# A change to a kernel

A Trainium2 kernel in raw Bass. Each change is traced through the code before it is run; then its result is given, and at the end why.

## The inputs

The reference program's inputs, by name, type and shape:

~~~text
x: float32 [12500, 64]
src: int32 [212500]
dst: int32 [212500]
edge_attr_32: float32 [212500, 32]
L0_gnn_Wq: float32 [64, 128]
L0_gnn_bq: float32 [128]
L0_gnn_Wk: float32 [64, 128]
L0_gnn_bk: float32 [128]
L0_gnn_Wv: float32 [64, 128]
L0_gnn_bv: float32 [128]
L0_gnn_We: float32 [32, 128]
L0_gnn_Wp: float32 [128, 64]
L0_gnn_bp: float32 [64]
L0_gnn_ln1_g: float32 [64]
L0_gnn_ln1_b: float32 [64]
L0_gnn_ln2_g: float32 [64]
L0_gnn_ln2_b: float32 [64]
L0_gnn_W1: float32 [64, 64]
L0_gnn_b1: float32 [64]
L0_gnn_W2: float32 [64, 64]
L0_gnn_b2: float32 [64]
~~~

## The kernel

This version passes the check below. Parts that the changes do not touch are left out, as marked.

~~~python
import numpy as np
import concourse.bass as bass
from concourse import mybir
from contextlib import ExitStack
F32 = mybir.dt.float32
I32 = mybir.dt.int32
ALU = mybir.AluOpType
ACT = mybir.ActivationFunctionType
X_AXIS = mybir.AxisListType.X
ENG = mybir.EngineType
N, C = 12500, 64
E, CE = 212500, 32
H = 2
Z = C + CE + 1
P = 128
NP, NT = 125, 100
T = 128
K = 32
G = 8
NG = K // G
CHUNKS = -(-E // (K * T))
TILES = CHUNKS * K
JB = TILES // P
PRE = 128
PADDED = PRE + TILES * T + T
LAST_TILES, LAST_ROWS = divmod(E - (TILES - G) * T, T)
R = H * K
NARROW, WIDE = 32, 128
BATCH = 256 // NARROW
SPAN = BATCH // 2 * NARROW
NW = N + WIDE
BIG = 1e30
EPS = 1e-5
PARTS, PT = 4, 25
OT = 4
OGROUPS = NT // OT
FULL_P = 112
def gnn_kernel(nc, x, src, dst, edge_attr, Wq, bq, Wk, bk, Wv, bv, We, Wp, bp,
               ln1_g, ln1_b, ln2_g, ln2_b, W1, b1, W2, b2, out):
    ctx = ExitStack()
    with ctx:
        ctx.enter_context(nc.allow_non_contiguous_dma(reason="weight vectors as columns, tile ends"))
        def sb(name, shape, dt=F32):
            return ctx.enter_context(nc.sbuf_tensor(name, shape, dt))
        def sem(name):
            return ctx.enter_context(nc.semaphore(name))
        table = nc.dram_tensor("table", [N, C], F32).ap()
        h_rows = nc.dram_tensor("h_rows", [N, C], F32).ap()
        dst_pad = nc.dram_tensor("dst_pad", [1, PADDED], I32).ap()
        dst_rows = nc.dram_tensor("dst_rows", [TILES, T], F32).ap()
        src_cols = nc.dram_tensor("src_cols", [P, TILES], I32).ap()
        rel_cols = nc.dram_tensor("rel_cols", [P, TILES], F32).ap()
# ... lines 53 to 81 left out
        def early(rows_, n):
            taken[0] += n
            return zT_flat[0:rows_, taken[0] - n:taken[0]]
# ... lines 85 to 106 left out
        keys = sb("keys", [1, 2, 2 * K + 2], I32)
        keys_b = sb("keys_b", [1, 2 * K + 2], I32)
# ... lines 109 to 127 left out
        banks = [ctx.enter_context(nc.psum_tensor(f"bank{i}", [P, 512], F32)) for i in range(8)]
# ... lines 129 to 133 left out
        def node_dma(eng, to, frm, signal):
            eng.dma_start(to[0:FULL_P], frm[0:FULL_P]).then_inc(signal, 16)
            eng.dma_start(to[FULL_P:NP], frm[FULL_P:NP]).then_inc(signal, 16)
# ... lines 137 to 159 left out
        SEGS = 5
# ... lines 161 to 163 left out
        with nc.Block() as block:
            @block.sync
            def _(sp):
                for p in range(PARTS):
                    node_dma(sp, xs[:, p * PT:(p + 1) * PT, :], x_v[:, p * PT:(p + 1) * PT, :], x_in[p])
                for p in range(PARTS):
                    cut = slice(p * PT, (p + 1) * PT)
                    sp.wait_ge(h_ready, p + 1)
                    node_dma(sp, h_v[:, cut, :], hs[:, cut, :], table_out)
                    sp.wait_ge(*((hn_ready, p + 1) if p < PARTS - 1 else (hn_last, 1)))
                    node_dma(sp, table_v[:, cut, :], hn[:, cut, :], table_out)
                sp.wait_ge(table_out, PARTS * 64)
            @block.scalar
            def _(act):
# ... lines 178 to 188 left out
                for w, to in ((Wq, wq), (Wk, wk), (Wv, wv), (We, we)):
                    act.dma_start(to[:, :], w).then_inc(weights_in, 16)
                for i, b in enumerate((bq, bk, bv)):
                    act.dma_start(bias[:, i, :], b.rearrange("(a n) -> a n", a=1)).then_inc(weights_in, 16)
                for i, b in enumerate((ln1_g, ln1_b, ln2_g, ln2_b, b1)):
                    act.dma_start(cols[:, i:i + 1], b.rearrange("(n a) -> n a", a=1)).then_inc(weights_in, 16)
                act.dma_start(wp[:, :, :], Wp.rearrange("(h c) o -> c h o", h=H)).then_inc(weights_in, 16)
                act.dma_start(w1[:, :], W1).then_inc(weights_in, 16)
                act.dma_start(w2[:, :], W2).then_inc(weights_in, 16)
                for i, b in enumerate((bp, b2)):
                    act.dma_start(rows[:, i, :], b.rearrange("(a n) -> a n", a=1).broadcast_to([P, C])).then_inc(weights_in, 16)
                act.wait_ge(edges_in, 96)
# ... lines 201 to 207 left out
                def ln_work(s, p):
                    cut = slice(p * PT, (p + 1) * PT)
                    act.wait_ge(ln_dve, ln_at[s, p])
                    if s == 0 and p > 0:
                        act.wait_ge(pool_ln, p)
                    if s in (0, 2):
                        nc.scalar.activation(hn[:, cut, :], xs[:, cut, :], ACT.Square).then_inc(ln_act, 1)
                    else:
                        st = stat[0:NP, 2 * (s // 2) + 1, cut]
                        nc.scalar.activation(st, st, ACT.Sqrt, bias=eps_col[0:NP, :], scale=1.0 / C).then_inc(ln_act, 1)
                done = 0
                act.wait_ge(ids_pad, 4)
                for i, (s, p) in enumerate(act_order):
                    ln_work(s, p)
                    if i % 2 == 1 and done < 8:
# ... lines 223 to 257 left out
                def final(p):
                    cut = slice(p * PT, (p + 1) * PT)
                    pool.wait_ge(inv_ok, p + 1)
                    nc.gpsimd.tensor_tensor(hn[:, cut, :], xs[:, cut, :],
                                            stat[0:NP, 5, cut].unsqueeze(2).broadcast_to([NP, PT, C]), ALU.mult)\
                      .then_inc(hn_ready, 1)
# ... lines 264 to 272 left out
            def _(pe):
                pe.wait_ge(ident_ok, 3)
                for which, lst in enumerate((src_f, dst_f)):
                    pe.wait_ge(ids_f, 2 - which)
                    for q in range(4):
# ... lines 278 to 293 left out
            def _(dve):
                chain = [0]
                def link(ins):
                    chain[0] += 1
                    ins.then_inc(dve_a, 1)
                    dve.wait_ge(dve_a, chain[0])
# ... lines 300 to 302 left out
                def centre(frm, st, cut):
                    link(nc.vector.tensor_reduce(st, frm[:, cut, :], X_AXIS, ALU.add))
                    link(nc.vector.tensor_scalar(st, st, 1.0 / C, None, ALU.mult))
                    nc.vector.tensor_tensor(xs[:, cut, :], frm[:, cut, :], st.unsqueeze(2).broadcast_to([NP, PT, C]),
                                            ALU.subtract).then_inc(ln_dve, 1)
                def segment(s, p):
                    cut = slice(p * PT, (p + 1) * PT)
                    if s == 0:
                        dve.wait_ge(x_in[p], 32)
                        if p == 0:
                            centre(xs, stat[0:NP, 0, cut], cut)
                        else:
                            link(nc.vector.tensor_reduce(stat[0:NP, 0, cut], xs[:, cut, :], X_AXIS, ALU.add))
                            nc.vector.tensor_scalar(stat[0:NP, 0, cut], stat[0:NP, 0, cut], 1.0 / C, None, ALU.mult)\
                              .then_inc(mean_ready, 1)
                            dve.wait_ge(mean_ready, p)
# ... lines 319 to 323 left out
                    elif s == 2:
# ... lines 325 to 327 left out
                        nc.vector.scalar_tensor_tensor(hs[:, cut, :], xs[:, cut, :], 0.0,
                                                       inv.unsqueeze(2).broadcast_to([NP, PT, C]),
                                                       ALU.max, ALU.mult).then_inc(h_ready, 1)
                        dve.wait_ge(h_ready, p + 1)
                        centre(hs, stat[0:NP, 2, cut], cut)
                    else:
                        dve.wait_ge(ln_act, ln_at[3, p])
                        inv = stat[0:NP, 5, cut]
                        if p < PARTS - 1:
                            nc.vector.reciprocal(inv, stat[0:NP, 3, cut]).then_inc(inv_ok, 1)
                        else:
                            link(nc.vector.reciprocal(inv, stat[0:NP, 3, cut]))
                            nc.vector.tensor_tensor(hn[:, cut, :], xs[:, cut, :], inv.unsqueeze(2).broadcast_to([NP, PT, C]),
# ... lines 341 to 344 left out
                B = TILES // 4
# ... lines 346 to 351 left out
                for q in range(4):
                    v = rel_t[:, q * B:(q + 1) * B]
                    link(nc.vector.tensor_tensor(v, v, banks[q][:, 0:B], ALU.subtract))
                nc.vector.tensor_reduce(flag[:, 0:1], rel_p, X_AXIS, ALU.max).then_inc(fl_dve, 1)
                dve.wait_ge(fl_pe, 1)
                link(nc.vector.tensor_reduce(flag_row[0:1, 0:1], banks[4][0:1, 0:P], X_AXIS, ALU.max))
                nc.vector.tensor_scalar(flag_row[0:1, 1:2], flag_row[0:1, 0:1], float(NARROW - 1), None, ALU.is_le)\
                  .then_inc(fl_dve, 1)
                dve.wait_ge(fl_dve, 2)
# ... lines 361 to 385 left out
        drop_ready = sem("drop_ready")
        dve_b = sem("dve_b")
        scan_done = sem("scan_done")
        passed = {nc.tensor: sem("pe_passed"), nc.gpsimd: sem("pool_passed")}
        def wait_apart(eng, signal, value):
            eng.wait_ge(signal, value)
            eng.sem_inc(passed[eng if eng in passed else (nc.tensor if eng.engine == ENG.PE else nc.gpsimd)], 1)
        def slot(par, g):
            return par * NG + g
        def over_chunks(eng, first, body, last):
            c = first
            if c % 2:
                body(c, 1, c // 2)
                c += 1
            pairs = (last - c) // 2
            with eng.Fori(c // 2, c // 2 + pairs) as i:
                body(i * 2, 0, i)
                body(i * 2 + 1, 1, i)
            if c + 2 * pairs < last:
                body(last - 1, (last - 1) % 2, (last - 1) // 2)
        def edge_phase(W, TB, span=None):
            BT = 256 // W
            NB = K // BT
            PB = BT // TB
            ZB = min(4, BT)
            HB = BT // ZB
            UN = H * (span or PB * W)
            def windows(eng, keys_ap, b, n=PB):
                first = 1 + 2 * b * BT
                _, v = nc.values_load_multi_w_load_instructions(
                    keys_ap[0:1, first:first + 2 * TB * (n - 1) + 1:2 * TB], engines=(eng,), min_val=0, max_val=N,
                    skip_runtime_bounds_check_because="dst is a node or the padding's node N")
                return v
            before = {b: [b - 2] for b in range(2, NB)}
            after = {NB - 1: [NB - 2, NB - 1]}
            if NB == 4:
                before, after = {2: [0], 3: [2]}, {2: [1], 3: [3]}
            def offset(v, w):
                return nc.s_assert_within(v[w] - v[0], 0, span - W,
                                          skip_runtime_bounds_check_because="every pair of tiles fits a window on this path")
            def pe_scores(pe, c, par, half, b, v):
                if not (isinstance(c, int) and c == 0 and b == 0):
                    pe.wait_ge(uw_sb, c * NB + b)
                width = span or W
                for w, first in enumerate(v):
                    for h in range(H):
                        last = nc.tensor.matmul(uw_ps[0:Z, (w * H + h) * width:(w * H + h + 1) * width], amat[:, h, :],
                                                hnT[:, bass.ds(first, width)], start=True, stop=True)
                last.then_inc(uw_ready, 1)
                if b * BT % G == 0:
                    g = b * BT // G
                    pe.wait_ge(gathered[slot(par, g)], half * (16 * G) + 16 * G)
                    extra = 16 if isinstance(c, int) and c == CHUNKS - 1 and g == NG - 1 else 0
                    pe.wait_ge(attrs_in[slot(par, g)], half * 16 + 16 + extra)
                for j in range(HB):
                    bank = (b * HB + j) % 2
                    if not (isinstance(c, int) and c == 0 and b * HB + j < 2):
                        pe.wait_ge(zt_sb, c * (NB * HB) + (b * HB + j - 1))
                    for i in range(ZB):
                        k = par * K + b * BT + j * ZB + i
                        last = nc.tensor.transpose(zt_ps[bank][0:Z, i * T:(i + 1) * T], z[:, k, :], ident[:, :])
                    last.then_inc(zt_ready, 1)
            def pe_scores_end(pe, c, par, half, b):
                cut = [uwin[:, w * H * W:(w + 1) * H * W] for w in range(PB)]
                if span:
                    v = windows(ENG.PE, keys[:, par, :], b)
                    cut = [uwin[:, 0:H * span].rearrange("z (h n) -> z h n", h=H)
                           [:, :, bass.ds(offset(v, w) if w else 0, W)]
                           for w in range(PB)]
                pe.wait_ge(uw_sb, c * NB + (b + 1))
                if not (isinstance(c, int) and c == 0 and b < 2):
                    pe.wait_ge(sc_read, c * NB + (b - 1))
                for j in range(HB):
                    pe.wait_ge(zt_sb, c * (NB * HB) + (b * HB + j + 1))
                    for i in range(ZB):
                        t = j * ZB + i
                        w = t // TB
                        last = nc.tensor.matmul(sc_ps[b % 2][:, t * H * W:(t + 1) * H * W],
                                                zT[:, b % 2, t * T:(t + 1) * T],
                                                cut[w], start=True, stop=True)
                last.then_inc(sc_ready, 1)
            def pe_sums(pe, c, par, b):
                pe.wait_ge(wmat_ready, c * NB + (b + 1))
                if not (isinstance(c, int) and c == 0 and b < 2):
                    pe.wait_ge(acc_added, c * (NB * PB) + (b - 1) * PB)
                for t in range(BT):
                    w = t // TB
                    last = nc.tensor.matmul(ag_ps[b % 2][0:Z, w * H * W:(w + 1) * H * W], z[:, par * K + b * BT + t, :],
                                            wmat[:, b % 2, t * H * W:(t + 1) * H * W],
                                            start=(t % TB == 0), stop=(t % TB == TB - 1))
                last.then_inc(tiles_summed, BT)
            def pe_alphas(pe, c):
                wait_apart(pe, alpha_ready, c * NB + NB)
                if not (isinstance(c, int) and c == 0):
                    wait_apart(pe, wexp_ready, c)
                nc.tensor.transpose(sn_ps[0:R, 0:T], alpha[:, :, :].rearrange("p h k -> p (h k)"), ident[:, :])\
                  .then_inc(alphaT_ready, 1)
            def pe_ends(pe, c):
                wait_apart(pe, top_ready, c + 1)
                ends = sn_ps[0:1, T:2 * T].rearrange("a (r two) -> a r two", two=2)
                nc.tensor.transpose(ends[:, :, 0], top[:, 0:1], ident[0:R, 0:R])
                nc.tensor.transpose(ends[:, :, 1], top[:, T - 1:T], ident[0:R, 0:R]).then_inc(ends_ready, 1)
            def pe_chunk_maxima(pe, c):
                wait_apart(pe, ends_top, c * H + H)
                rows_v = top_ends[:, :, :].rearrange("a h (k two) -> a (h k) two", two=2)
                for j in range(2):
                    last = nc.tensor.matmul(sn_ps[0:R, 2 * T + j:2 * T + j + 1], rows_v[:, :, j], ones[0:1, 0:1],
                                            start=True, stop=True)
                last.then_inc(ends_cols, 1)
                pe.wait_ge(fade_ready, c + 1)
                nc.tensor.matmul(sn_ps[0:Z, 2 * T + 2:2 * T + 4], ones[0:1, 0:Z], fade[0:1, :], start=True, stop=True)\
                  .then_inc(fade_ps, 1)
            def pe_log_weights(pe, c):
                wait_apart(pe, logw_ready, c + 1)
                nc.tensor.transpose(sn_ps[:, 2 * T + R:2 * T + 2 * R], top2[:, :], ident[0:R, 0:R]).then_inc(logwT, 1)
            def pe_step(pe, c, par, half, sums=True):
                wait_apart(pe, meta_in[par], half * 64 + 64)
                n = 1 if span else PB
                v = windows(ENG.PE, keys[:, par, :], 0, n)
                for b in range(NB):
                    pe_scores(pe, c, par, half, b, v)
                    if sums and b == 0:
                        pe_alphas(pe, c - 1)
                    if sums and b == 1:
                        pe_chunk_maxima(pe, c - 1)
                    if sums:
                        for k in before.get(b, ()):
                            pe_sums(pe, c - 1, 1 - par, k)
                    if b + 1 < NB:
                        v = windows(ENG.PE, keys[:, par, :], b + 1, n)
                    pe_scores_end(pe, c, par, half, b)
                    if sums and b == 0:
                        pe_ends(pe, c - 1)
                    if sums and b == 1:
                        pe_log_weights(pe, c - 1)
                    if sums and b != NB - 1:
                        for k in after.get(b, ()):
                            pe_sums(pe, c - 1, 1 - par, k)
                if sums:
                    for k in after[NB - 1]:
                        pe_sums(pe, c - 1, 1 - par, k)
            def tensor(pe):
                pe_step(pe, 0, 0, 0, sums=False)
                over_chunks(pe, 1, lambda c, par, half: pe_step(pe, c, par, half), CHUNKS - 1)
                pe_step(pe, CHUNKS - 1, 1, CHUNKS // 2 - 1)
                pe_alphas(pe, CHUNKS - 1)
                pe_ends(pe, CHUNKS - 1)
                pe_chunk_maxima(pe, CHUNKS - 1)
                pe_log_weights(pe, CHUNKS - 1)
                for b in range(NB):
                    pe_sums(pe, CHUNKS - 1, 1, b)
            def act_fade(act, c):
                act.wait_ge(drop_ready, c + 1)
                nc.scalar.activation(fade[:, :], drop[:, :], ACT.Exp).then_inc(fade_ready, 1)
            def act_weights(act, c):
                act.wait_ge(logwT, c + 1)
                if not (isinstance(c, int) and c == 0):
                    act.wait_ge(wmat_ready, c * NB)
                nc.scalar.activation(wexp[:, :, :].rearrange("p h k -> p (h k)"), sn_ps[:, 2 * T + R:2 * T + 2 * R],
                                     ACT.Exp).then_inc(wexp_ready, 1)
            def act_step(act, c, par, half, sums=True):
                for b in range(NB):
                    act.wait_ge(uw_ready, c * NB + (b + 1))
                    if not (isinstance(c, int) and c == 0 and b == 0):
                        act.wait_ge(sc_ready, c * NB + b)
                    nc.scalar.activation(uwin[:, 0:UN], uw_ps[0:Z, 0:UN], ACT.Copy).then_inc(uw_sb, 1)
                    for j in range(HB):
                        act.wait_ge(zt_ready, c * (NB * HB) + (b * HB + j + 1))
                        nc.scalar.activation(zT[:, b % 2, j * ZB * T:(j + 1) * ZB * T], zt_ps[(b * HB + j) % 2][0:Z, 0:ZB * T],
                                             ACT.Copy).then_inc(zt_sb, 1)
                    if sums and b == 1:
                        act_fade(act, c - 1)
                        act_weights(act, c - 1)
            def scalar(act):
                act_step(act, 0, 0, 0, sums=False)
                over_chunks(act, 1, lambda c, par, half: act_step(act, c, par, half), CHUNKS)
                act_fade(act, CHUNKS - 1)
                act_weights(act, CHUNKS - 1)
            IN_SUMS, IN_SCORES, IN_SCAN = NB, NB, 14
            per_step = IN_SUMS + IN_SCORES + IN_SCAN
            class Own:
                def __init__(self, dve, start):
                    self.dve, self.start, self.n = dve, start, 0
                def link(self, ins):
                    self.n += 1
                    ins.then_inc(dve_b, 1)
                    self.dve.wait_ge(dve_b, self.start + self.n)
            def dve_pick(own, offsets, b):
                own.link(nc.vector.tensor_tensor(
                    pick[:, :].rearrange("p (t w) -> p t w", w=W),
                    iota[:, 0:W].unsqueeze(1).broadcast_to([P, BT, W]),
                    offsets[:, b * BT:(b + 1) * BT].unsqueeze(2).broadcast_to([P, BT, W]), ALU.is_equal))
            def picked():
                return pick[:, :].rearrange("p (t w) -> p t w", w=W).unsqueeze(2).broadcast_to([P, BT, H, W])
            def four(ap):
                return ap.rearrange("p (t h w) -> p t h w", h=H, w=W)
            def dve_weights(dve, own, c, b):
                dve_pick(own, rel_b[:, :], b)
                if b == 0:
                    dve.wait_ge(wexp_ready, c + 1)
                if not (isinstance(c, int) and c == 0 and b < 2):
                    dve.wait_ge(tiles_summed, c * K + (b - 1) * BT)
                w = wexp[:, :, b * BT:(b + 1) * BT].rearrange("p h t -> p t h").unsqueeze(3).broadcast_to([P, BT, H, W])
                nc.vector.tensor_tensor(four(wmat[:, b % 2, :]), picked(), w, ALU.mult).then_inc(wmat_ready, 1)
                dve.wait_ge(wmat_ready, c * NB + (b + 1))
            def dve_add(dve, c, b, v):
                dve.wait_ge(tiles_summed, c * K + (b + 1) * BT)
                for w in range(PB):
                    if not (isinstance(c, int) and c == 0 and b + w == 0):
                        dve.wait_ge(acc_added, c * (NB * PB) + (b * PB + w))
                    a = acc[0:Z, :, bass.ds(v[w], W)]
                    nc.vector.tensor_tensor(a, a, ag_ps[b % 2][0:Z, w * H * W:(w + 1) * H * W]
                                            .rearrange("p (h w) -> p h w", h=H), ALU.add).then_inc(acc_added, 1)
            def dve_scores(dve, own, c, par, half, b):
                if b == 0:
                    dve.wait_ge(meta_in[par], half * 64 + 64)
                dve_pick(own, rel[:, par, :], b)
                dve.wait_ge(sc_ready, c * NB + (b + 1))
                if not (isinstance(c, int) and c == 0 and b == 0):
                    dve.wait_ge(alpha_ready, c * NB + b)
                nc.vector.tensor_tensor(four(prod[:, :]), four(sc_ps[b % 2][:, :]), picked(), ALU.mult).then_inc(sc_read, 1)
                dve.wait_ge(sc_read, c * NB + (b + 1))
                if b == 0 and not (isinstance(c, int) and c == 0):
                    dve.wait_ge(alphaT_ready, c)
                nc.vector.tensor_reduce(alpha[:, :, b * BT:(b + 1) * BT].rearrange("p h t -> p t h"),
                                        four(prod[:, :]), X_AXIS, ALU.add).then_inc(alpha_ready, 1)
            def dve_tile_maxima(dve, own, c, par):
                d = drow[:, par, :]
                kk = keys[:, par, :]
                own.link(nc.vector.tensor_tensor(keep[:, 1:T], d[:, 1:T], d[:, 0:T - 1], ALU.is_equal))
                own.link(nc.vector.tensor_scalar(keep[:, 1:T], keep[:, 1:T], 2 * BIG, -BIG, ALU.mult, ALU.add))
                own.link(nc.vector.tensor_tensor(keep2[:, 0:2 * K], kk[:, 1:2 * K + 1], kk[:, 0:2 * K], ALU.is_equal))
                own.link(nc.vector.tensor_scalar(keep2[:, 0:2 * K], keep2[:, 0:2 * K], 2 * BIG, -BIG, ALU.mult, ALU.add))
                dve.wait_ge(alphaT_ready, c + 1)
                own.link(nc.vector.tensor_tensor_scan(far[:, :], keep[:, 0:T], sn_ps[0:R, 0:T], -BIG, ALU.min, ALU.max))
                nc.vector.tensor_tensor_scan(top[:, T - 1::-1], keep[:, T:0:-1], far[:, T - 1::-1], -BIG, ALU.min, ALU.max)\
                  .then_inc(top_ready, 1)
            def dve_chunk_maxima(dve, own, c, par):
                dve.wait_ge(ends_ready, c + 1)
                for h in range(H):
                    ins = nc.vector.tensor_tensor_scan(fwd2[:, h, :], keep2[:, 0:2 * K], sn_ps[0:1, T + h * 2 * K:T + (h + 1) * 2 * K],
                                                       carry[:, h:h + 1], ALU.min, ALU.max)
                    own.link(ins)
                for h in range(H):
                    nc.vector.tensor_tensor_scan(top_ends[:, h, ::-1], keep2[:, 2 * K:0:-1], fwd2[:, h, ::-1], -BIG,
                                                 ALU.min, ALU.max).then_inc(ends_top, 1)
                dve.wait_ge(ends_top, c * H + H)
                own.link(nc.vector.scalar_tensor_tensor(gone[:, :], top_ends[:, :, 0], keep2[0:1, 0:1], carry[:, :], ALU.min, ALU.max))
                nc.vector.tensor_tensor(drop[:, :], carry[:, :], gone[:, :], ALU.subtract).then_inc(drop_ready, 1)
                dve.wait_ge(drop_ready, c + 1)
                own.link(nc.vector.tensor_copy(carry[:, :], top_ends[:, :, 2 * K - 1]))
            def dve_log_weights(dve, own, c, par):
                d = drow[:, par, :]
                kk = keys[:, par, :]
                nc.vector.memset(spare[:, :], 0.0)
                _, open_node = nc.values_load_multi_w_load_instructions(
                    kk[0:1, 0:1], engines=(ENG.DVE,), min_val=0, max_val=N,
                    skip_runtime_bounds_check_because="dst is a node or the padding's node N")
                own.link(nc.vector.tensor_scalar(far[:, :], d, d[:, 0:1], -BIG, ALU.not_equal, ALU.mult))
                dve.wait_ge(ends_cols, c + 1)
                dve.wait_ge(fade_ps, c + 1)
                own.link(nc.vector.scalar_tensor_tensor(top2[:, :], far[:, :], sn_ps[0:R, 2 * T:2 * T + 1], top[:, :], ALU.add, ALU.max))
                own.link(nc.vector.tensor_scalar(far[:, :], d, d[:, T - 1:T], -BIG, ALU.not_equal, ALU.mult))
                own.link(nc.vector.scalar_tensor_tensor(top[:, :], far[:, :], sn_ps[0:R, 2 * T + 1:2 * T + 2], top2[:, :], ALU.add, ALU.max))
                if isinstance(c, int) and c == 0:
                    dve.wait_ge(acc_zero, 1)
                else:
                    dve.wait_ge(acc_added, c * (NB * PB))
                node = acc[0:Z, :, bass.ds(open_node[0], 1)]
                own.link(nc.vector.tensor_tensor(node, node, sn_ps[0:Z, 2 * T + 2:2 * T + 4].unsqueeze(2), ALU.mult))
                nc.vector.tensor_tensor(top2[:, :], sn_ps[0:R, 0:T], top[:, :], ALU.subtract).then_inc(logw_ready, 1)
                nc.vector.tensor_copy(rel_b[:, :], rel[:, par, :])
                nc.vector.tensor_copy(keys_b[:, :], kk).then_inc(scan_done, 1)
                dve.wait_ge(scan_done, c + 1)
            def dve_summed(dve, own, c, k, behind=lambda: None):
                dve.wait_ge(scan_done, c + 1)
                nc.vector.memset(spare[:, :], 0.0)
                v = windows(ENG.DVE, keys_b[:, :], k)
                behind()
                dve_add(dve, c, k, v)
                if k + 2 < NB:
                    dve_weights(dve, own, c, k + 2)
            def dve_step(dve, c, par, half, sums=True):
                own = Own(dve, (c - 1) * per_step + IN_SCORES if sums else 0)
                if sums:
                    dve_tile_maxima(dve, own, c - 1, 1 - par)
                for b in range(NB):
                    if sums:
                        for k in before.get(b, ()):
                            dve_summed(dve, own, c - 1, k)
                    dve_scores_b = lambda b=b: dve_scores(dve, own, c, par, half, b)
                    later = after.get(b, ()) if sums else ()
                    if not later:
                        dve_scores_b()
                    for j, k in enumerate(later):
                        dve_summed(dve, own, c - 1, k, dve_scores_b if j == 0 else lambda: None)
                    if sums and b == 0:
                        dve_chunk_maxima(dve, own, c - 1, 1 - par)
                        dve_log_weights(dve, own, c - 1, 1 - par)
                    if sums and b == 1:
                        dve_weights(dve, own, c - 1, 0)
                        dve_weights(dve, own, c - 1, 1)
                assert own.n == (per_step if sums else IN_SCORES), own.n
            def vector(dve):
                dve_step(dve, 0, 0, 0, sums=False)
                over_chunks(dve, 1, lambda c, par, half: dve_step(dve, c, par, half), CHUNKS)
                own = Own(dve, (CHUNKS - 1) * per_step + IN_SCORES)
                dve_tile_maxima(dve, own, CHUNKS - 1, (CHUNKS - 1) % 2)
                dve_chunk_maxima(dve, own, CHUNKS - 1, (CHUNKS - 1) % 2)
                dve_log_weights(dve, own, CHUNKS - 1, (CHUNKS - 1) % 2)
                dve_weights(dve, own, CHUNKS - 1, 0)
                dve_weights(dve, own, CHUNKS - 1, 1)
                for b in range(NB):
                    dve_summed(dve, own, CHUNKS - 1, b)
                dve.wait_ge(acc_added, CHUNKS * NB * PB)
            return tensor, scalar, vector
        narrow_phase = edge_phase(NARROW, 2, SPAN)
        wide_phase = edge_phase(WIDE, 1)
        def either(engine, builder, which):
            _, v = nc.values_load_multi_w_load_instructions(narrow_i[0:1, 0:1], engines=(engine,), min_val=0, max_val=1,
                                                            skip_runtime_bounds_check_because="a comparison's result")
            with builder.If(v[0] > 0):
                narrow_phase[which](builder)
            with builder.Else():
                wide_phase[which](builder)
        with nc.Block() as block:
            @block.gpsimd
            def _(pool):
                def gather(c, par, half):
                    for g in range(NG):
                        if g == 0:
                            wait_apart(pool, idx_in[par], half * 16 + 16)
                        if not (isinstance(c, int) and c < 2):
                            wait_apart(pool, tiles_summed, (c - 2) * K + (g + 1) * G)
                        for k in range(g * G, (g + 1) * G):
                            pool.indirect_dma_start(z[:, par * K + k, 0:C], None, table,
                                                    bass.IndirectOffsetOnAxis(ap=idx[:, par, k:k + 1], axis=0))\
                                .then_inc(gathered[slot(par, g)], 16)
# ... lines 724 to 727 left out
            def _(sp):
                def attrs(c, par, g):
                    cols_ = z[:, par * K + g * G:par * K + (g + 1) * G, C:C + CE]
                    first = (c * NG + g) * G * T
                    sp.dma_start(cols_, edge_attr[bass.ds(first, G * T), :].rearrange("(k p) f -> p k f", p=T))\
                      .then_inc(attrs_in[slot(par, g)], 16)
                def loads(c, par, half, last=False):
                    early = isinstance(c, int) and c < 2
                    if not early:
                        for g in range(NG):
                            sp.wait_ge(gathered[slot(par, g)], half * (16 * G))
                    sp.dma_start(idx[:, par, :], src_cols[:, bass.ds(c * K, K)]).then_inc(idx_in[par], 16)
                    if not early:
                        sp.wait_ge(scan_done, c - 1)
                    sp.dma_start(rel[:, par, :], rel_cols[:, bass.ds(c * K, K)]).then_inc(meta_in[par], 16)
                    ends = dst_pad[0, bass.ds(c * (K * T) + (PRE - 1), (K + 1) * T)].rearrange("(k e) -> k e", e=T)[:, 0:2]
                    sp.dma_start(keys[:, par, :].rearrange("a (k two) -> a k two", two=2), ends.unsqueeze(0))\
                      .then_inc(meta_in[par], 16)
                    for h in range(H):
                        sp.dma_start(drow[h * K:(h + 1) * K, par, :], dst_rows[bass.ds(c * K, K), :]).then_inc(meta_in[par], 16)
                    for g in range(NG):
                        if not early:
                            sp.wait_ge(tiles_summed, (c - 2) * K + (g + 1) * G)
                        if last and g == NG - 1:
# ... lines 752 to 755 left out
                            sp.dma_start(z[0:LAST_ROWS, k0 + LAST_TILES, C:C + CE], edge_attr[e0 + LAST_TILES * T:E, :])\
                              .then_inc(attrs_in[slot(par, g)], 16)
                        else:
                            attrs(c, par, g)
                loads(0, 0, 0)
                loads(1, 1, 0)
                over_chunks(sp, 2, lambda c, par, half: loads(c, par, half), CHUNKS - 2)
                loads(CHUNKS - 2, 0, CHUNKS // 2 - 1)
                loads(CHUNKS - 1, 1, CHUNKS // 2 - 1, last=True)
            @block.tensor
            def _(pe):
# ... lines 767 to 773 left out
                uz, uh = unit[:, 0:Z], unit[:, Z:Z + C + 1]
                for i, (w, last_row) in enumerate(((wq, 0), (wk, 1), (wv, 2))):
                    n = C + 1 if i == 0 else Z
                    for h in range(H):
                        o = banks[3 + i][0:C, h * 128:h * 128 + n]
                        hc = slice(h * C, (h + 1) * C)
                        nc.tensor.matmul(o, w[:, hc], spread_q[:, :] if i == 0 else spread[:, :], start=True, stop=False)
                        if i:
                            nc.tensor.matmul(o, we[:, hc], spread_e[:, :], start=False, stop=False)
                        last = nc.tensor.matmul(o, bias[:, i, hc], uh if i == 0 else uz, start=False, stop=True)
                    last.then_inc(w_pe, 1)
                pe.wait_ge(w_act, 3)
# ... lines 786 to 795 left out
                pe.wait_ge(z_ones, 1)
                either(ENG.PE, pe, 0)
            @block.scalar
            def _(act):
                def columns(q):
                    act.wait_ge(hn_t, q + 1)
                    v = hnT[0:C, 0:N].rearrange("c (p t) -> c t p", t=NT)[:, q * OT:(q + 1) * OT, :]
                    nc.scalar.activation(v, zt_ps[q % 2][0:C, 0:OT * NP].rearrange("c (t p) -> c t p", p=NP), ACT.Copy)\
                      .then_inc(hn_c, 1)
                for q in range(NT // OT):
                    columns(q)
                for i, (w, n) in enumerate(((wqT, C + 1), (wkT, Z), (wvT, Z))):
                    act.wait_ge(w_pe, i + 1)
                    nc.scalar.activation(w[:, :, :], banks[3 + i][0:C, 0:256].rearrange("c (h n) -> c h n", h=H)[:, :, 0:n],
# ... lines 810 to 814 left out
                nc.scalar.activation(vmat[:, :, 0:C], banks[7][0:Z, 0:256].rearrange("c (h n) -> c h n", h=H)[:, :, 0:C],
                                     ACT.Copy).then_inc(w_act, 1)
                either(ENG.Activation, act, 1)
            @block.vector
            def _(dve):
                k = [0]
                def link(ins):
                    k[0] += 1
                    ins.then_inc(w_late, 1)
                    dve.wait_ge(w_late, k[0])
                nc.vector.memset(z[:, :, Z - 1:Z], 1.0).then_inc(z_ones, 1)
                link(nc.vector.memset(spread[:, :], 0.0))
                g, b = cols[:, 0:1], cols[:, 1:2]
                link(nc.vector.tensor_scalar(spread[:, 0:C], ident[0:C, 0:C], g, None, ALU.mult))
                link(nc.vector.tensor_copy(spread[:, Z - 1:Z], b))
                link(nc.vector.tensor_scalar(spread_q[:, 0:C], ident[0:C, 0:C], g, None, ALU.mult))
                link(nc.vector.tensor_copy(spread_q[:, C:C + 1], b))
                link(nc.vector.tensor_copy(spread_e[:, C:C + CE], ident[0:CE, 0:CE]))
# ... lines 833 to 840 left out
                link(nc.vector.tensor_tensor(b1c[:, :], banks[2][0:C, 0:1], cols[:, 4:5], ALU.add))
                nc.vector.tensor_scalar(w1[:, :], w1[:, :], cols[:, 2:3], None, ALU.mult).then_inc(w_dve, 1)
                dve.wait_ge(w_dve, 2)
                dve.wait_ge(hn_c, NT // OT)
                nc.vector.memset(acc[0:Z, :, :], 0.0).then_inc(acc_zero, 1)
                either(ENG.DVE, dve, 2)
        at = [0]
        def room(n, shape_to, np_=NP):
            v = zflat[0:np_, at[0]:at[0] + n]
            at[0] += n
            return v.rearrange(*shape_to[0:1], **shape_to[1])
        tc_ = ("p (t c) -> p t c", dict(c=C))
        GS = OT * C
# ... lines 854 to 870 left out
        def of(v, g, n=1):
            return v[:, bass.ds(g * OT, n * OT)]
# ... lines 873 to 882 left out
        LINKS = 6
        LAG = 3
        def there(g):
            return not isinstance(g, int) or 0 <= g < OGROUPS
        def slots(eng, slot):
            def one(g):
                b = g - LAG
                slot(g, g % 2, b, b % 2, (b - 1) // 2, g // 2 if g % 2 == 0 and g < OGROUPS else None)
            peeled = LAG + 4
            for g in range(peeled):
                one(g)
            with eng.Fori((peeled - LAG) // 2, OGROUPS // 2 - 2) as i:
                slot(i * 2 + LAG, 1, i * 2, 0, i - 1, None)
                slot(i * 2 + (LAG + 1), 0, i * 2 + 1, 1, i, i + 2)
            for g in range(OGROUPS - 2, OGROUPS + LAG + 1):
                one(g)
        with nc.Block() as block:
            @block.sync
            def _(sp):
                def load(g, s):
                    for v, to in ((h_v, hb[s]), (x_v, xb[s])):
                        node_dma(sp, to, v[:, bass.ds(g * OT, OT), :], hx_in[s])
                def store(g, s):
                    sp.wait_ge(fin_ready, g + 1)
                    node_dma(sp, out_v[:, bass.ds(g * OT, OT), :], fin[s], out_done[s])
                def following(g, s):
                    sp.wait_ge(ox_ready, g - 1)
                    load(g, s)
                BEHIND = LAG + 1
# ... lines 912 to 925 left out
            def _(act):
                def pack(g, s):
                    if not isinstance(g, int) or g > 1:
                        act.wait_ge(pr_ready, g - 1)
                    v = acc[0:Z, :, 0:N].rearrange("z h (p t) -> z h t p", t=NT)[:, :, bass.ds(g * OT, OT), :]
                    for h in range(H):
                        nc.scalar.activation(st[s][:, h], v[:, h], ACT.Copy).then_inc(st_ready, 1)
                def slot(g, s, b, z, half, e):
                    if there(b):
                        act.wait_ge(oT_ps, b + 1)
                        nc.scalar.activation(oT[z], banks[4][0:C, 0:OT * NP], ACT.Copy).then_inc(oT_sb, 1)
                    if there(g + 1):
                        pack(g + 1, 1 - s)
                    if there(g):
                        act.wait_ge(oc_ready, g + 1)
                        nc.scalar.activation(osq[s], of(oc, g), ACT.Square).then_inc(sq_ready, 1)
                    if e is not None:
                        act.wait_ge(var_ready, g + 1)
                        n = 1 if isinstance(e, int) and e == 0 else 2
                        v = of(var, g - (n - 1), n)
                        nc.scalar.activation(v, v, ACT.Sqrt, bias=eps_col[0:NP, :], scale=1.0 / C).then_inc(sd_ready, 1)
                    if there(b):
                        act.wait_ge(hid_ps, b + 1)
                        nc.scalar.activation(hT[z], banks[5][0:C, 0:OT * NP], ACT.Gelu, bias=b1c[:, :]).then_inc(hid_sb, 1)
# ... lines 950 to 953 left out
                def body(g, s, i):
                    pool.wait_ge(hx_in[s], i * 64 + 64)
                    nc.gpsimd.tensor_tensor(hb[s], hb[s], rows[0:NP, 0, :].unsqueeze(1).broadcast_to([NP, OT, C]), ALU.add)\
                      .then_inc(hbp_ready, 1)
                    nc.gpsimd.tensor_tensor(xb[s], xb[s], rows[0:NP, 1, :].unsqueeze(1).broadcast_to([NP, OT, C]), ALU.add)\
                      .then_inc(xb_ready, 1)
                    pool.wait_ge(o_ready, g + 1)
                    pool.wait_ge(xb_ready, g + 1)
                    nc.gpsimd.tensor_tensor(of(ob, g), oo[s], xb[s], ALU.add).then_inc(ox_ready, 1)
# ... lines 963 to 969 left out
            def _(pe):
                def project(g, s):
                    pe.wait_ge(st_ready, g * H + H)
                    if not (isinstance(g, int) and g < 2):
                        pe.wait_ge(pr_read, g * H - H)
                    for h in range(H):
                        for t in range(OT):
                            last = nc.tensor.matmul(banks[2 * s + h][0:NP, t * (C + 1):(t + 1) * (C + 1)], st[s][:, h, t, :], vmat[:, h, :],
                                                    start=True, stop=True)
                    last.then_inc(pr_ready, 1)
                def turn(b, s):
                    wait_apart(pe, norm_ready, b + 1)
                    if not (isinstance(b, int) and b == 0):
                        wait_apart(pe, oT_sb, b)
                    for t in range(OT):
                        last = nc.tensor.transpose(banks[4][0:C, t * NP:(t + 1) * NP], on[s][:, t, :], ident[0:NP, 0:NP])
                    last.then_inc(oT_ps, 1)
                def second(b, s):
                    pe.wait_ge(hid_sb, b + 1)
                    if not (isinstance(b, int) and b < 2):
                        pe.wait_ge(fin_ready, b - 1)
                    for t in range(OT):
                        last = nc.tensor.matmul(banks[6 + s][0:NP, t * C:(t + 1) * C], hT[s][:, t * NP:(t + 1) * NP], w2[:, :],
                                                start=True, stop=True)
                    last.then_inc(y_ps, 1)
                def first(b, s):
                    wait_apart(pe, oT_sb, b + 1)
                    if not (isinstance(b, int) and b == 0):
                        wait_apart(pe, hid_sb, b)
                    nc.tensor.matmul(banks[5][0:C, 0:OT * NP], w1[:, :], oT[s], start=True, stop=True).then_inc(hid_ps, 1)
                def slot(g, s, b, z, half, e):
                    if there(g):
                        project(g, s)
                    if there(b):
                        turn(b, z)
                    if there(b - 1):
                        second(b - 1, 1 - z)
                    if there(b):
                        first(b, z)
                slots(pe, slot)
            @block.vector
            def _(dve):
                def centre(g, s):
                    n = [0]
                    def link(ins):
                        n[0] += 1
                        ins.then_inc(dve_c, 1)
                        dve.wait_ge(dve_c, g * LINKS + n[0])
# ... lines 1018 to 1037 left out
                def variance(g, s):
                    dve.wait_ge(sq_ready, g + 1)
                    nc.vector.tensor_reduce(of(var, g), osq[s], X_AXIS, ALU.add).then_inc(var_ready, 1)
                def end_round(e, g):
                    n = 1 if isinstance(e, int) and e == 0 else 2
                    dve.wait_ge(sd_ready, e + 1)
                    nc.vector.memset(spare[:, :], 0.0)
                    v = of(var, g - (n - 1), n)
                    nc.vector.reciprocal(v, v).then_inc(inv_ready, 1)
                    dve.wait_ge(inv_ready, e + 1)
                def normalise(b, s):
                    if not (isinstance(b, int) and b < 2):
                        dve.wait_ge(oT_ps, b - 1)
                    nc.vector.tensor_tensor(on[s], of(oc, b), of(var, b).unsqueeze(2).broadcast_to([NP, OT, C]), ALU.mult)\
                      .then_inc(norm_ready, 1)
                def finish(b, s, half):
                    dve.wait_ge(y_ps, b + 1)
                    dve.wait_ge(ox_ready, b + 1)
                    if not isinstance(b, int) or b > 1:
                        dve.wait_ge(out_done[s], half * 32)
                    nc.vector.tensor_tensor(fin[s], banks[6 + s][0:NP, 0:OT * C].rearrange("p (t c) -> p t c", c=C), of(ob, b),
                                            ALU.add).then_inc(fin_ready, 1)
                def slot(g, s, b, z, half, e):
                    if there(g):
                        centre(g, s)
                    if there(b - 1):
                        finish(b - 1, 1 - z, half)
                    if there(g):
                        variance(g, s)
                    if e is not None:
                        end_round(e, g)
                    if there(b + 1):
                        normalise(b + 1, 1 - z)
                slots(dve, slot)
    return nc
_INS = ["x", "src", "dst", "edge_attr_32"] + [
    "L0_gnn_" + n for n in ("Wq", "bq", "Wk", "bk", "Wv", "bv", "We", "Wp", "bp", "ln1_g", "ln1_b", "ln2_g", "ln2_b",
                            "W1", "b1", "W2", "b2")]
def kernel(**inputs):
    import concourse.bacc as _bacc
    from concourse.bass_utils import run_bass_kernel_spmd as _run
    nc = _bacc.Bacc("TRN2", target_bir_lowering=False, num_devices=1)
    arrays, args = {}, []
    for name in _INS:
        a = np.ascontiguousarray(inputs[name])
        arrays[f"in_{name}"] = a
        args.append(nc.dram_tensor(f"in_{name}", a.shape, mybir.dt.from_np(a.dtype), kind="ExternalInput").ap())
    out = nc.dram_tensor("out_0", (N, C), F32, kind="ExternalOutput").ap()
    gnn_kernel(nc, *args, out)
    return _run(nc, [arrays], core_ids=[0]).results[0]["out_0"]
~~~

## The check

Each version is built for the chip and then run in the instruction-level simulator with its race detector on. The run must end, and the outputs must be finite and agree with the reference within bounds. A version can fail by a data race, a semaphore race, a deadlock, NaN or inf, wrong values, a read of memory that it has not written, or a refusal by the build. The simulator fills memory that was never written with NaN and refuses most reads of bytes that still belong to an earlier tile.

## Change 1, to the kernel above

~~~diff
--- before.py
+++ after.py
@@ -416,14 +416,11 @@
                     keys_ap[0:1, first:first + 2 * TB * (n - 1) + 1:2 * TB], engines=(eng,), min_val=0, max_val=N,
                     skip_runtime_bounds_check_because="dst is a node or the padding's node N")
                 return v
-            before = {b: [b - 2] for b in range(2, NB)}
-            after = {NB - 1: [NB - 2, NB - 1]}
-            if NB == 4:
-                before, after = {2: [0], 3: [2]}, {2: [1], 3: [3]}
+            summed = {b: range(max(0, 2 * (b - NB // 2)), 2 * (b - NB // 2) + 2) for b in range(NB // 2, NB)}
             def offset(v, w):
                 return nc.s_assert_within(v[w] - v[0], 0, span - W,
                                           skip_runtime_bounds_check_because="every pair of tiles fits a window on this path")
-            def pe_scores(pe, c, par, half, b, v):
+            def pe_scores(pe, c, par, half, b, v, between):
                 if not (isinstance(c, int) and c == 0 and b == 0):
                     pe.wait_ge(uw_sb, c * NB + b)
                 width = span or W
@@ -432,6 +429,7 @@
                         last = nc.tensor.matmul(uw_ps[0:Z, (w * H + h) * width:(w * H + h + 1) * width], amat[:, h, :],
                                                 hnT[:, bass.ds(first, width)], start=True, stop=True)
                 last.then_inc(uw_ready, 1)
+                between()
                 if b * BT % G == 0:
                     g = b * BT // G
                     pe.wait_ge(gathered[slot(par, g)], half * (16 * G) + 16 * G)
@@ -503,27 +501,21 @@
                 n = 1 if span else PB
                 v = windows(ENG.PE, keys[:, par, :], 0, n)
                 for b in range(NB):
-                    pe_scores(pe, c, par, half, b, v)
-                    if sums and b == 0:
-                        pe_alphas(pe, c - 1)
-                    if sums and b == 1:
-                        pe_chunk_maxima(pe, c - 1)
-                    if sums:
-                        for k in before.get(b, ()):
+                    def between(b=b):
+                        if sums and b == 0:
+                            pe_alphas(pe, c - 1)
+                        if sums and b == 1:
+                            pe_chunk_maxima(pe, c - 1)
+                        for k in summed.get(b, ()) if sums else ():
                             pe_sums(pe, c - 1, 1 - par, k)
-                    if b + 1 < NB:
-                        v = windows(ENG.PE, keys[:, par, :], b + 1, n)
-                    pe_scores_end(pe, c, par, half, b)
+                    pe_scores(pe, c, par, half, b, v, between)
                     if sums and b == 0:
                         pe_ends(pe, c - 1)
                     if sums and b == 1:
                         pe_log_weights(pe, c - 1)
-                    if sums and b != NB - 1:
-                        for k in after.get(b, ()):
-                            pe_sums(pe, c - 1, 1 - par, k)
-                if sums:
-                    for k in after[NB - 1]:
-                        pe_sums(pe, c - 1, 1 - par, k)
+                    if b + 1 < NB:
+                        v = windows(ENG.PE, keys[:, par, :], b + 1, n)
+                    pe_scores_end(pe, c, par, half, b)
             def tensor(pe):
                 pe_step(pe, 0, 0, 0, sums=False)
                 over_chunks(pe, 1, lambda c, par, half: pe_step(pe, c, par, half), CHUNKS - 1)
@@ -553,8 +545,9 @@
                         act.wait_ge(zt_ready, c * (NB * HB) + (b * HB + j + 1))
                         nc.scalar.activation(zT[:, b % 2, j * ZB * T:(j + 1) * ZB * T], zt_ps[(b * HB + j) % 2][0:Z, 0:ZB * T],
                                              ACT.Copy).then_inc(zt_sb, 1)
+                    if sums and b == 0:
+                        act_fade(act, c - 1)
                     if sums and b == 1:
-                        act_fade(act, c - 1)
                         act_weights(act, c - 1)
             def scalar(act):
                 act_step(act, 0, 0, 0, sums=False)
@@ -657,12 +650,10 @@
                 nc.vector.tensor_copy(rel_b[:, :], rel[:, par, :])
                 nc.vector.tensor_copy(keys_b[:, :], kk).then_inc(scan_done, 1)
                 dve.wait_ge(scan_done, c + 1)
-            def dve_summed(dve, own, c, k, behind=lambda: None):
+            def dve_summed(dve, own, c, k):
                 dve.wait_ge(scan_done, c + 1)
                 nc.vector.memset(spare[:, :], 0.0)
-                v = windows(ENG.DVE, keys_b[:, :], k)
-                behind()
-                dve_add(dve, c, k, v)
+                dve_add(dve, c, k, windows(ENG.DVE, keys_b[:, :], k))
                 if k + 2 < NB:
                     dve_weights(dve, own, c, k + 2)
             def dve_step(dve, c, par, half, sums=True):
@@ -670,17 +661,12 @@
                 if sums:
                     dve_tile_maxima(dve, own, c - 1, 1 - par)
                 for b in range(NB):
-                    if sums:
-                        for k in before.get(b, ()):
-                            dve_summed(dve, own, c - 1, k)
-                    dve_scores_b = lambda b=b: dve_scores(dve, own, c, par, half, b)
-                    later = after.get(b, ()) if sums else ()
-                    if not later:
-                        dve_scores_b()
-                    for j, k in enumerate(later):
-                        dve_summed(dve, own, c - 1, k, dve_scores_b if j == 0 else lambda: None)
+                    for k in summed.get(b, ()) if sums else ():
+                        dve_summed(dve, own, c - 1, k)
                     if sums and b == 0:
                         dve_chunk_maxima(dve, own, c - 1, 1 - par)
+                    dve_scores(dve, own, c, par, half, b)
+                    if sums and b == 0:
                         dve_log_weights(dve, own, c - 1, 1 - par)
                     if sums and b == 1:
                         dve_weights(dve, own, c - 1, 0)
~~~

### Trace

**Step 1. Hunks in order.**
- `edge_phase` head: `before`/`after` become one `summed` map. `pe_scores` gains an argument `between`.
- `pe_scores` body: `between()` is called after the `uw_ps` matmuls and before the `zt_ps` transposes.
- `pe_step`: `pe_alphas`, `pe_chunk_maxima` and `pe_sums` move into `between`. `pe_ends` and `pe_log_weights` move ahead of `pe_scores_end`. Buffers: `sn_ps`, `ag_ps`, `top`, `top2`, `fade`.
- `act_step`: `act_fade` moves from b=1 to b=0 (`drop`, `fade`, `fade_ready`).
- `dve_summed`: `behind` is removed, so windows and add are adjacent (`keys_b`, `acc`, `acc_added`).
- `dve_step`: `dve_chunk_maxima` moves before `dve_scores(c,0)`, and two `dve_summed` calls precede the scores in each block of the second half.

**Step 2. Is every block summed once?** Narrow: W=32, TB=2, BT=8, NB=4, PB=4, ZB=4, HB=2. `summed` = {2: 0..1, 3: 2..3}. Wide: BT=2, NB=16, PB=2, HB=1. b=8 gives `range(0,2)`, b=9 gives `range(2,4)`, b=15 gives `range(14,16)`. Each k occurs once and in rising order, so the cumulative waits keep their meaning. `between(b=b)` binds its own b, and `for k in summed.get(b, ()) if sums else ():` parses as a conditional iterable.

**Step 3. Own counter.** `dve_tile_maxima` links 5, `dve_chunk_maxima` 2+1+1=4, `dve_log_weights` 5: 14 = `IN_SCAN`. Four picks come from scores and four from weights (2 at b=1, 2 through `k + 2 < NB`). The total is 22 = `per_step`. Wide: 16+16+14 likewise. The assert holds, and each link waits on its own count in program order.

**Step 4. Does block 0 of a middle step, c=5 narrow, deadlock?**
- PE: `uw_ps` matmuls need `uw_sb` ≥ 20, the previous chunk's copies. `pe_alphas(4)` needs `alpha_ready` ≥ 20, set by DVE's scores of step 4, and `wexp_ready` ≥ 4, set in ACT's step 4.
- PE transposes need `zt_sb` ≥ 39 and 40. ACT supplies 40 in step 4.
- ACT: `uw_ready` ≥ 21, `sc_ready` ≥ 20, copy, then `zt_ready` 41 and 42, then `act_fade(4)` on `drop_ready` ≥ 5.
- DVE: tile maxima wait `alphaT_ready` ≥ 5, then set `top_ready` 5. PE's `pe_ends(4)` sets `ends_ready` 5. DVE's chunk maxima run and set `ends_top` 10 and `drop_ready` 5.
- PE's `pe_scores_end(5,0)` needs `uw_sb` 21 and `zt_sb` 41, 42, all incremented by ACT ahead of its fade wait.

No edge returns to PE's later work. DVE then meets `sc_ready` ≥ 21.

**Step 5. Block 1, c=5.** PE runs uw on `uw_sb` ≥ 21, then `pe_chunk_maxima(4)`: `ends_top` ≥ 10 and `fade_ready` ≥ 5. Would ACT be stuck waiting for PE's b=1 transposes, which now follow this wait? It would if the fade had stayed at b=1; the added `if sums and b == 0: act_fade(act, c - 1)` closes that.

DVE's `dve_log_weights(4)` waits `ends_cols` ≥ 5 and `fade_ps` ≥ 5, both set here. It sets `logw_ready` 5. PE transposes `top2` (`logwT` 5), then runs `pe_scores_end(5,1)`. ACT's `act_weights` follows its b=1 copies, whose transposes PE issued before `pe_log_weights`. It waits `logwT` ≥ 5 and `wmat_ready` ≥ 16. DVE scores block 1 on `sc_ready` ≥ 22, then weights 0 and 1 on `wexp_ready` ≥ 5. No cycle.

**Step 6. Blocks 2 and 3, c=5.** PE at b=2: uw needs `uw_sb` ≥ 22. `pe_sums(4,0)` needs `wmat_ready` ≥ 17 and `acc_added` ≥ 4·16−4=60. `pe_sums(4,1)` needs 18 and 64. Both weights are from DVE's b=1.

DVE: summed 0 waits `tiles_summed` ≥ 136, adds to 68, then weight 2 waits `tiles_summed` ≥ 136. Summed 1 waits 144, adds to 72, weight 3 waits 144. Then come the scores of block 2.

PE at b=3: sums 2 needs `wmat_ready` 19 and `acc_added` 68. Sums 3 needs 20 and 72. All were produced in DVE's b=2, ahead of its scores. Wide b=9 has sums 2 and 3 on weights made at b=8: the same shape.

**Step 7. First and last trips.** Step 0 has `sums=False`, so `between` does nothing. At c=1, k=0 and k=1 carry integer c−1=0 and skip the `acc_added` wait in a peeled call. `dve_log_weights(0)` waits `acc_zero`, before any add. CHUNKS=52, so 1 is peeled, PE loops over pairs up to 50 and calls 51 separately, while ACT and DVE peel 51 by `c + 2 * pairs < last`. The tails keep alphas, ends, chunk maxima, log weights, then sums. ACT's tail fade and weights match.

**Step 8. Can `sn_ps` be hit from two engines?** The Trainium skill's PSUM page says different engines touching one bank and quadrant at once raise a collision, even at other columns, so columns do not excuse anything.
- `pe_alphas` writes after `wexp_ready` (ACT's read done), and DVE's last read precedes `logw_ready`, which precedes that.
- DVE's first scan reads after `alphaT_ready`. `pe_ends` waits `top_ready`, a later DVE instruction after a linked scan.
- DVE's forward scans read after `ends_ready`. PE's next write waits `ends_top`, both increments.
- The fade matmul follows. DVE's next read is behind both `ends_cols` and `fade_ps`; the newly interposed `dve_scores` reads only `sc_ps`.
- `pe_log_weights` writes after `logw_ready`, and ACT reads after `logwT`.

Every hand-over is ordered.

**Step 9. SBUF reuse under the new order.**
- `alpha` block 0 is overwritten after `dve.wait_ge(alphaT_ready, c)`.
- `top_ends` and `drop` are rewritten after the previous `ends_cols` and `fade_ps` waits. `fade` is rewritten after `drop_ready`, which follows that `fade_ps`.
- `top2` is rewritten after the earlier `wexp_ready` wait, which implies its transpose ended.
- `pick` readers are waited through `sc_read` or `wmat_ready` before a new pick, and `prod` readers through `alpha_ready` before `prod` is rewritten.
- `wmat[k%2]` is rewritten after `tiles_summed` for k−2.
- `keys_b` and `rel_b` are copied in block 0, after the previous step's DVE loads and linked picks.
- `carry` is still rewritten after `drop_ready`.

The open node's scaling of `acc` happens at b=0, before any add of chunk c−1 at b=2, so values keep their order.

**Step 10. `ag_ps` with two sums back to back.** Sums 0 uses bank 0 and sums 1 bank 1. While DVE reads `ag_ps[0]`, PE may write `ag_ps[1]`. `pe_sums(4,2)` returns to bank 0 only at `acc_added` ≥ 68, all four adds of block 0. Accumulation pairs stay adjacent within a bank. The exact bank aliases are left out.

**Step 11. DMA side.** `keys[par]`, `rel[par]` and `drow[par]` for c+2 are loaded after `scan_done` ≥ c+1, fired in step c+1 behind `pe_alphas(c)`, hence after PE's last window load of chunk c. The z half for c+2 waits `tiles_summed` c·K+(g+1)·G, while PE transposed those tiles in step c. Step c needs gathers that rely on sums of c−2, finished in step c−1. No wait on a DMA semaphore was dropped, so the next increments stay ordered behind the waits.

**Step 12. Registers and removed code.** `v` lives from its load before `pe_scores_end(b)` to the next uw, as before. On DVE the values no longer span a scores call, which shortens their life. The removed callback carried no wait of its own.

**Step 13. Weighing.** No fault was met. The riskiest change is PE waiting for `fade_ready` before its block-1 transposes. ACT's move of `act_fade` to b=0 closes it, with `drop_ready` coming from chunk maxima placed before the scores. The version is expected to pass.

Verdict before the run: it passes the check (chance of passing: 93 in 100).

### Result

The version passed the check.

## Why change 1 passed

A near version deadlocked:

~~~text
DeadlockException: Deadlock detected!
simulate(): machine quiescent with 17 timeline(s) still parked — deadlock:
  Core 0: PE waits for ACT, ACT waits for PE.
  The program has branches, so an instruction said to be still to come may never run.
  Core 0: PE is stuck at I-1571 (Matmult, kernel.py:494): fade_ready (Sem170) is 0 and must be >= 1. ACT I-6536 (Activati
~~~

From that version to this one:

~~~diff
--- before.py
+++ after.py
@@ -503,4 +503,6 @@
                 for b in range(NB):
                     def between(b=b):
+                        if sums and b == 0:
+                            pe_alphas(pe, c - 1)
                         if sums and b == 1:
                             pe_chunk_maxima(pe, c - 1)
@@ -509,12 +511,10 @@
                     pe_scores(pe, c, par, half, b, v, between)
                     if sums and b == 0:
-                        pe_alphas(pe, c - 1)
+                        pe_ends(pe, c - 1)
+                    if sums and b == 1:
+                        pe_log_weights(pe, c - 1)
                     if b + 1 < NB:
                         v = windows(ENG.PE, keys[:, par, :], b + 1, n)
                     pe_scores_end(pe, c, par, half, b)
-                    if sums and b == 0:
-                        pe_ends(pe, c - 1)
-                    if sums and b == 1:
-                        pe_log_weights(pe, c - 1)
             def tensor(pe):
                 pe_step(pe, 0, 0, 0, sums=False)
@@ -546,6 +546,7 @@
                         nc.scalar.activation(zT[:, b % 2, j * ZB * T:(j + 1) * ZB * T], zt_ps[(b * HB + j) % 2][0:Z, 0:ZB * T],
                                              ACT.Copy).then_inc(zt_sb, 1)
+                    if sums and b == 0:
+                        act_fade(act, c - 1)
                     if sums and b == 1:
-                        act_fade(act, c - 1)
                         act_weights(act, c - 1)
             def scalar(act):
@@ -663,7 +664,8 @@
                     for k in summed.get(b, ()) if sums else ():
                         dve_summed(dve, own, c - 1, k)
+                    if sums and b == 0:
+                        dve_chunk_maxima(dve, own, c - 1, 1 - par)
                     dve_scores(dve, own, c, par, half, b)
                     if sums and b == 0:
-                        dve_chunk_maxima(dve, own, c - 1, 1 - par)
                         dve_log_weights(dve, own, c - 1, 1 - par)
                     if sums and b == 1:
~~~

The tightest place is block 1 of each step with sums. In `between`, PE runs `pe_chunk_maxima(pe, c - 1)` after the `uw_ps` matmuls and before the block's `zt_ps` transposes, and inside it stands `pe.wait_ge(fade_ready, c + 1)`. ACT cannot pass its block-1 copies into `zT` until those transposes raise `zt_ready`. The fade must therefore come earlier in ACT's stream. The lines `if sums and b == 0:` / `act_fade(act, c - 1)` put it there. Its own wait, `drop_ready`, depends on PE only through work issued before block 1's `between`.

The near version already had `pe_chunk_maxima` in that place but kept `act_fade` under `b == 1`, after the `zT` copies. Its message shows PE at a Matmult with `fade_ready` 0 where 1 is needed. That is the fade matmul in the first step with sums, `pe_chunk_maxima(0)`. ACT's entry is cut off; likely it is the block-1 copy waiting on `zt_ready`. "PE waits for ACT, ACT waits for PE" fits that pair.

The deciding rule comes from the code: each engine's stream stops at an unmet wait, and here each increment stood behind the other engine's wait. The near version also differs in other placements. No version with only the fade moved was run.

The trace in hindsight. Step 5 decided it: it names the cycle that the near version met and the line that breaks it. Step 7 is false in "PE loops over pairs up to 50" and "ACT and DVE peel 51 by `c + 2 * pairs < last`". With CHUNKS 52, PE's call has last 51: chunk 1 is peeled, 24 pairs cover 2 to 49, and that test peels 50. ACT and DVE have last 52: 25 pairs cover 2 to 51, and the test is false. The order is unaffected. Step 10 left the bank aliases open because their lines are left out. The pass shows no conflict under the simulator and settles nothing about the chip.

To carry over. When a wait on another engine is moved ahead of work which that engine's next instructions need, check that the awaited increment precedes those instructions in the other engine's own stream, starting with the first trip.
